# A change to a kernel

A Trainium2 kernel in raw Bass. Each change is traced through the code before it is run; then its result is given, and at the end why.

## The inputs

From the reference program:

~~~python
kernel_name = 'mk_early_fusion_embed_d1_tok_img768_r4_4c2aba'
~~~

The reference program's inputs, by name, type and shape:

~~~text
x: float32 [16, 3, 112, 112]
x_txt: int32 [16, 128]
L0_tok_W: float32 [192, 768]
L0_tok_b: float32 [192]
L0_txt_color_W: float32 [4, 64]
L0_txt_shape_W: float32 [4, 64]
L0_txt_quantity_W: float32 [4, 64]
L0_txt_special_W: float32 [6, 192]
L0_attn_w_qkv: float32 [576, 192]
L0_attn_w_out: float32 [192, 192]
L0_attn_b_out: float32 [192]
L0_ffn_w1: float32 [192, 96]
L0_ffn_b1: float32 [96]
L0_ffn_w2: float32 [96, 8]
L0_ffn_b2: float32 [8]
L0_ffn_down_w: float32 [8, 192, 256]
L0_ffn_down_b: float32 [8, 256]
L0_ffn_up_w: float32 [8, 256, 192]
L0_ffn_gamma: float32 [192]
L0_ffn_beta: float32 [192]
~~~

## The kernel

This version passes the check below. Parts that the changes do not touch are left out, as marked.

~~~python
from contextlib import ExitStack
import numpy as np
import concourse.bass as bass
# ... lines 4 to 9 stand in the diff
AX_X = mybir.AxisListType.X
B = 16
NI, NT = 49, 128
N = NI + NT
T = B * N
C = 192
CP = C // 2
H, D = 12, 16
NUM = N // 4
KP = 6
NPATCH = B * NI
VOC = 70
E, ED = 8, 256
LN_EPS = 1e-5
GATE_EPS = 1e-8
BLK = 472
NBLK = T // BLK
TT = 118
SUB = BLK // TT
TPAD = T + 16
QW = 192
REST = N - 128
PW = 64 + REST
UNITS = 3
PAIRS = H // 2
NPAIR = B * PAIRS
PER = 2 * PAIRS
NIT = NPAIR // PER
GROUPS = PAIRS // 2
T0W = 128 + PW + 128
# ... lines 40 to 48 stand in the diff
def pair_steps(first, last):
    return range(-2 if first else 0, PER + (DRAIN if last else 0))
def looped(eng, body):
    body(0, True, False)
    with eng.Fori(1, NIT - 1, 1) as it:
        body(it, False, False)
# ... lines 55 to 108 stand in the diff
        q_st, k_st, o = [None] * 2, [None] * 2, 0
        for u in range(2):
            q_st[u], o = carve(area_a, o, [128, H, QW], BF16)
            k_st[u], o = carve(area_a, o, [128, H, N], BF16)
        part, o = [None] * 2, 0
        rest = [None] * 2
# ... lines 115 to 128 stand in the diff
        n_mv = sb("n_mv", [TT, NTILE, 2])
        n_var = sb("n_var", [TT, NTILE])
        n_rstd = sb("n_rstd", [TT, NTILE])
        hn_b = [sb(f"hn_b{u}", [CP, 2, QW]) for u in range(2)]
# ... lines 133 to 152 stand in the diff
        expl = sb("expl", [TT, NTILE, E])
        kept = sb("kept", [TT, NTILE, E])
        sum_k = sb("sum_k", [TT, NTILE])
        sum_e = sb("sum_e", [TT, NTILE])
        gate = sb("gate", [TT, NTILE, E])
        gate_b = sb("gate_b", [TT, SUB, E])
        stats = sb("stats", [TT, SUB, 6])
# ... lines 160 to 166 stand in the diff
        onehot_done, embed_mm, embed_img, embed_txt = (sem(n) for n in
            ("onehot_done", "embed_mm", "embed_img", "embed_txt"))
        h_tp, n_stat, n_mv_done, n_var_done, n_rstd_done, xn_done, xn_tp, hn_done, h2_out, h2b_done = (
            sem(n) for n in ("h_tp", "n_stat", "n_mv_done", "n_var_done", "n_rstd_done", "xn_done", "xn_tp",
                             "hn_done", "h2_out", "h2b_done"))
        qk_mm, part_a, rest_a, part_b, part_c, pad_stored = (sem(n) for n in
            ("qk_mm", "part_a", "rest_a", "part_b", "part_c", "pad_stored"))
        parts_stored = [sem(f"parts_stored{u}") for u in range(2)]
        hnb_in = [sem(f"hnb_in{u}") for u in range(2)]
        stack_in = [sem(f"stack_in{u}") for u in range(2)]
        s_mm_b, s_mm, max_b, max_done, exp1_b, exp1_a, rsum_done, att_done, tr_mm, exp2_done, pv_mm = (sem(n) for n in
            ("s_mm_b", "s_mm", "max_b", "max_done", "exp1_b", "exp1_a", "rsum_done", "att_done", "tr_mm", "exp2_done", "pv_mm"))
        v_mm, v_out, o_out, sum2_tp, rsum2_done, rep_done, rsum2_tp, onorm_done, proj_mm, h_added = (sem(n) for n in
            ("v_mm", "v_out", "o_out", "sum2_tp", "rsum2_done", "rep_done", "rsum2_tp", "onorm_done", "proj_mm", "h_added"))
        g1_mm, g1_done, logit_mm, logit_done, route_dve, route_exp = (sem(n) for n in
            ("g1_mm", "g1_done", "logit_mm", "logit_done", "route_dve", "route_exp"))
        down_mm, z_done, up_mm, acc_done = (sem(n) for n in
            ("down_mm", "z_done", "up_mm", "acc_done"))
# ... lines 185 to 252 stand in the diff
            sp.dma_start(out_v[:, 0:SUB, :], y_out[:]).then_inc(y_stored, 16)
            with sp.Fori(1, NBLK, 1) as i:
                sp.wait_ge(y_done, i + 1)
                sp.dma_start(out_v[:, bass.ds(i * SUB, SUB), :], y_out[:]).then_inc(y_stored, 16)
            sp.wait_ge(y_stored, 16 * NBLK)
# ... lines 258 to 263 stand in the diff
                    for k in range(KP):
# ... lines 265 to 314 stand in the diff
                def scores(k):
                    h, u = 2 * (k % PAIRS), k // PAIRS % 2
                    if k % PAIRS == 0:
                        pe.wait_ge(stack_in[u], it * 256 + 256 * (k // PAIRS // 2 + 1))
                    wait(pe, exp1_b, PER * it + k)
                    for e in range(2):
                        last = mm(bank[2][64 * e:64 * e + 64, 0:N], q_st[u][:, h + e, 128:QW],
# ... lines 322 to 386 left out
                for s in pair_steps(first, last_it):
# ... lines 388 to 396 left out
                        sums_back((s - 4) // 2)
                    if s % PAIRS == 5 and live((s + 1) // PAIRS, PAIRS):
                        v_proj((s + 1) // PAIRS)
# ... lines 400 to 421 stand in the diff
                    for half in range(2):
# ... lines 423 to 432 stand in the diff
                        pe.wait_ge(acc_done, E * i + e - 1)
                    for s in range(SUB):
                        for half in range(2):
                            last = mm(bank[4 + 2 * (e % 2) + s // 2][0:TT, C * (s % 2):C * (s % 2) + C],
                                      z[e % 2][:, half, TT * s:TT * s + TT], w_up[:, 2 * e + half, :],
                                      start=(half == 0), stop=(half == 1))
                    last.then_inc(up_mm, 1)
# ... lines 440 to 447 left out
        @block.scalar
        def _(act):
            fn = nc.scalar.activation
# ... lines 451 to 481 stand in the diff
                        act.wait_ge(rest_a, q + 1)
                        fn(part[u][:, 3 + t, :], rest[u][:, t, :], ACT.Copy).then_inc(part_b, 1)
            def attention(it, first, last_it):
                def live(k, unit=1):
                    return (not first or k >= 0) and (not last_it or k < PER // unit)
                def exp1(k, units):
                    src = [bank[k % 2][:, 0:N], bank[k % 2][:, N:2 * N], bank[2][:, 0:N]]
                    for w in units:
                        ins = fn(e1[k % 2][:, w, :], src[w], ACT.Exp, bias=neg_max[k % 2][:, w:w + 1],
# ... lines 491 to 509 left out
                for s in pair_steps(first, last_it):
# ... lines 511 to 514 left out
                    if live(s + 2):
                        act.wait_ge(max_b, PER * it + s + 3)
# ... lines 517 to 519 left out
                    if live(s + 2):
                        act.wait_ge(max_done, PER * it + s + 3)
                        exp1(s + 2, (0, 1)).then_inc(exp1_a, 1)
# ... lines 523 to 536 stand in the diff
                        act.wait_ge(down_mm, 2 * E * i + 2 * e + half + 1)
                        if half == 0 and not (first and e < 2):
                            act.wait_ge(up_mm, E * i + e - 1)
                        fn(z[e % 2][:, half, :], bank[(2 * e + half) % 4][:, 0:BLK], ACT.Gelu,
                           bias=down_b[:, 2 * e + half:2 * e + half + 1]).then_inc(z_done, 1)
# ... lines 542 to 545 left out
        def _(dve):
# ... lines 547 to 554 left out
            dve.wait_ge(zeroed, 1)
            for u in range(2):
# ... lines 557 to 612 stand in the diff
                def maxima(k):
                    dve.wait_ge(s_mm_b, PER * it + k + 1)
                    v.tensor_reduce(neg_max[k % 2][:, 2:3], bank[2][:, 0:N], AX_X, ALU.max, negate=True)\
                        .then_inc(max_b, 1)
                    dve.wait_ge(s_mm, PER * it + k + 1)
# ... lines 618 to 657 left out
            def logits(n):
                dve.wait_ge(logit_mm, n + 1)
# ... lines 660 to 669 stand in the diff
            flat = [TT, NTILE, E * E]
            v.tensor_reduce(top[:], logit[:], AX_X, ALU.max).then_inc(fin_dve, 1)
            v.tensor_tensor(cmp_ge, of_j, of_e, ALU.is_ge).then_inc(fin_dve, 1)
            v.tensor_tensor(cmp_gt[:], of_j, of_e, ALU.is_gt).then_inc(fin_dve, 1)
            dve.wait_ge(fin_dve, 1)
            v.tensor_tensor(shifted[:], logit[:], top[:].unsqueeze(2).to_broadcast([TT, NTILE, E]),
                            ALU.subtract).then_inc(route_dve, 1)
            dve.wait_ge(fin_dve, 3)
# ... lines 678 to 701 left out
            def experts(i, first):
# ... lines 703 to 730 left out
                v.tensor_tensor(acc, acc, gamma[:].unsqueeze(1).to_broadcast([TT, SUB, C]), ALU.mult)\
                    .then_inc(fin_dve, 1)
                dve.wait_ge(fin_dve, 15 + 3 * i)
                dve.wait_ge(h2b_done, 1)
                wait(dve, y_stored, 16 * i)
                v.tensor_tensor(y_out[:], acc, h2b[:, bass.ds(i * SUB, SUB), :], ALU.add).then_inc(y_done, 1)
            experts(0, True)
            with dve.Fori(1, NBLK, 1) as i:
                experts(i, False)
# ... lines 740 to 764 stand in the diff
                    wait(pool, rsum2_tp, PER // 2 * it + j)
                    g.tensor_tensor(rsum2_rep[:].rearrange("p c j d -> p (c j) d"),
# ... lines 767 to 775 stand in the diff
            def experts(i, first):
                pool.wait_ge(mv_done, i + 1)
                g.tensor_tensor(vy[:], mv[:, :, 1], eps[:].to_broadcast([TT, SUB]), ALU.add).then_inc(vy_done, 1)
# ... lines 779 to 784 left out
def constants():
    f = np.float32
    q = np.arange(128)
    k = np.arange(N)
    def mask(rows):
        return np.where((rows % NUM)[:, None] == (k % NUM)[None, :], f(0.5), f(1.0)).astype(f)
    pos = np.arange(NT, dtype=f)[:, None]
    inv = np.exp(-(np.arange(0, C, 2, dtype=f) / f(C)) * f(np.log(10000.0))).astype(f)
    ang = (pos * inv).astype(f)
    pe = np.stack([np.sin(ang), np.cos(ang)], axis=-1).reshape(NT, C).astype(f)
    scale = np.where(np.arange(2 * C) < C, f(D) ** f(-0.5), f(1.0)).astype(f)
    e = np.arange(E)
    return {
        "iota": np.arange(VOC, dtype=f)[:, None],
        "pe": pe.T.reshape(2, CP, NT).transpose(1, 0, 2),
        "eps": np.full((TT, 1), LN_EPS, f),
        "neg_half": np.full((128, 1), -0.5, f),
        "qk_scale": scale.reshape(3, 128).T,
        "ident": np.eye(128, dtype=f),
        "mask_a": mask(q),
        "mask_b": mask(128 + q % 64),
        "mask_r": np.roll(mask(q), REST, axis=1),
        "earlier": np.broadcast_to((e[None, :] < e[:, None]).astype(f), (TT, E, E)),
    }
def kernel(**inputs):
    import concourse.bacc as bacc
    from concourse.bass_utils import run_bass_kernel_spmd
    i = {k: np.asarray(v) for k, v in inputs.items()}
    def chunks(w):
# ... lines 814 to 819 stand in the diff
        "b_tok": i["L0_tok_b"].reshape(2, CP).T,
# ... lines 821 to 835 stand in the diff
    aps = {k: nc.dram_tensor(f"in_{k}", v.shape, mybir.dt.from_np(v.dtype), kind="ExternalInput").ap()
           for k, v in arrays.items()}
# ... lines 838 to 841 left out
~~~

## The check

Each version is built for the chip and then run in the instruction-level simulator with its race detector on. The run must end, and the outputs must be finite and agree with the reference within bounds. A version can fail by a data race, a semaphore race, a deadlock, NaN or inf, wrong values, a read of memory that it has not written, or a refusal by the build. The simulator fills memory that was never written with NaN and refuses most reads of bytes that still belong to an earlier tile.

## Change 1, to the kernel above

~~~diff
--- before.py
+++ after.py
@@ -4,6 +4,7 @@
 from concourse import mybir
 F32 = mybir.dt.float32
 BF16 = mybir.dt.bfloat16
+F32R = mybir.dt.float32r
 I32 = mybir.dt.int32
 ALU = mybir.AluOpType
 ACT = mybir.ActivationFunctionType
@@ -40,9 +41,19 @@
 AT1 = 192
 AT2 = AT1 + N
 ATW = AT2 + 192
+NTILE = NBLK * SUB
+F0, F1 = 128, C - 128
+WCHUNK = 256
 DRAIN = 5
 Q_PART = [0, 0, 0, 1, 1, 1, 2, 2]
 K_PART = [0, 1, 2, 0, 1, 2, 0, 1]
+EARLY = (("ident", (128, 128)), ("w_qk", (CP, 2, 2 * C)), ("qk_scale", (128, 3)),
+         ("neg_half", (128, 1)), ("eps", (TT, 1)))
+LATE = (("mask_a", (128, N)), ("mask_r", (128, N)), ("mask_b", (128, N)), ("w_v", (CP, 2, C)),
+        ("w_o", (128, GROUPS, C)), ("b_o", (CP, 2)), ("b1", (CP, 1)), ("w2", (CP, E)),
+        ("earlier", (TT, E, E)), ("down_b", (128, 2 * E)))
+def words(shape):
+    return int(np.prod(shape[1:]))
 def wait(eng, sem, value):
     if not (isinstance(value, int) and value <= 0):
         eng.wait_ge(sem, value)
@@ -55,54 +66,55 @@
     body(NIT - 1, False, True)
 def build(nc, a, out):
     with ExitStack() as ctx:
-        def sb(name, shape, dt=F32):
-            return ctx.enter_context(nc.sbuf_tensor(name, shape, dt))
+        def sb(name, shape, dt=F32, phase=ctx):
+            return phase.enter_context(nc.sbuf_tensor(name, shape, dt))
         def sem(name):
             return ctx.enter_context(nc.semaphore(name))
         bank = [ctx.enter_context(nc.psum_tensor(f"bank{i}", [128, 512], F32)) for i in range(8)]
         parts_dram = nc.dram_tensor("qk_parts", (3, 2 * C, TPAD), BF16).ap()
         hT = sb("hT", [CP, 2, T])
-        hn = sb("hn", [CP, 2, TPAD])
-        w_tok = sb("w_tok", [128, KP, C])
         b_tok = sb("b_tok", [CP, 2])
         table = sb("table", [VOC, C])
         iota = sb("iota", [VOC, 1])
         pe_sb = sb("pe_sb", [CP, 2, NT])
-        neg_half = sb("neg_half", [128, 1])
-        eps = sb("eps", [TT, 1])
         one = sb("one", [128, 1])
-        w_qk = sb("w_qk", [CP, 2, 2 * C])
-        qk_scale = sb("qk_scale", [128, 3])
-        w_v = sb("w_v", [CP, 2, C])
-        w_o = sb("w_o", [128, GROUPS, C])
-        b_o = sb("b_o", [CP, 2])
-        ident = sb("ident", [128, 128])
-        mask_a = sb("mask_a", [128, N])
-        mask_r = sb("mask_r", [128, N])
-        mask_b = sb("mask_b", [128, N])
-        w1 = sb("w1", [CP, 2, CP])
-        b1 = sb("b1", [CP, 1])
-        w2 = sb("w2", [CP, E])
+        early = sb("early", [128, sum(words(s) for _, s in EARLY)])
+        late = sb("late", [128, sum(words(s) for _, s in LATE)])
+        w1_hi = sb("w1_hi", [128, CP], F32R)
+        w1_lo = sb("w1_lo", [128, CP], F32R)
+        w1_1 = sb("w1_1", [128, CP], F32R)
         b2 = sb("b2", [TT, E])
-        earlier = sb("earlier", [TT, E, E])
-        down_b = sb("down_b", [128, 2 * E])
         gamma = sb("gamma", [TT, C])
         beta = sb("beta", [TT, C])
         zero = sb("zero", [128, 16], BF16)
-        area_a = sb("area_a", [128, 8960])
-        area_b = sb("area_b", [128, 7168])
         area_c = sb("area_c", [128, 7264])
+        with ExitStack() as until_attention:
+            area_b, area_h, area_a, area_d = (
+                sb(name, [128, size], phase=until_attention) for name, size in
+                (("area_b", 9216), ("area_h", 2 * TPAD), ("area_a", 8960), ("area_d", 5440)))
+        wd_hi, wd_lo, wd_1 = (sb(name, [128, E * ED], F32R) for name in ("wd_hi", "wd_lo", "wd_1"))
+        w_up = sb("w_up", [128, 2 * E, C])
+        x_hi, x_lo, x1_hi, x1_lo = (sb(name, [128, T], F32R) for name in ("x_hi", "x_lo", "x1_hi", "x1_lo"))
+        area_e = sb("area_e", [128, 9216 + 2 * TPAD + 8960 + 5440 - 9216 - 4 * T])
         def carve(area, at, shape, dt=F32):
             n = int(np.prod(shape[1:]))
-            words = n if dt is not BF16 else n // 2
-            v = area[0:shape[0], at:at + words]
+            size = n if dt is not BF16 else n // 2
+            v = area[0:shape[0], at:at + size]
             if dt is not F32:
                 v = v.bitcast(dt)
             names = ["x", "y", "z"][:len(shape) - 1]
             if len(names) > 1:
                 v = v.rearrange(f"p ({' '.join(names)}) -> p {' '.join(names)}",
                                 **dict(zip(names[1:], shape[2:])))
-            return v, at + words
+            return v, at + size
+        packed = {}
+        for area, fields in ((early, EARLY), (late, LATE)):
+            o = 0
+            for name, shape in fields:
+                packed[name], o = carve(area, o, list(shape))
+        (ident, w_qk, qk_scale, neg_half, eps, mask_a, mask_r, mask_b, w_v, w_o, b_o, b1, w2, earlier,
+         down_b) = (packed[name] for name, _ in EARLY + LATE)
+        hn, o = carve(area_h, 0, [CP, 2, TPAD])
         x_patch, o = carve(area_a, 0, [128, KP, NPATCH])
         tok_i, o = carve(area_a, o, [VOC, B * NT], I32)
         onehot, o = carve(area_a, o, [VOC, B * NT])
@@ -115,14 +127,21 @@
         for u in range(2):
             part[u], o = carve(area_b, o, [128, 9, BLK], BF16)
             rest[u], o = carve(area_b, o, [128, 3, BLK])
-        w_down, o = carve(area_b, 0, [CP, 2, E * ED])
-        w_up, o = carve(area_b, o, [128, 2 * E, C])
-        NTILE = NBLK * SUB
-        h2b, o = carve(area_a, 0, [TT, NTILE, C])
-        xn, o = carve(area_c, 0, [TT, NTILE, C])
+        wd_raw, o = carve(area_c, 0, [128, E * ED])
+        wd_1_raw, o = carve(area_c, o, [128, E * ED])
+        w1_raw, o = carve(area_c, o, [128, CP])
+        w1_1_raw, o = carve(area_c, o, [128, CP])
+        h2b, o = carve(area_e, 0, [TT, NTILE, C])
+        cmp_ge, o = carve(area_e, o, [TT, NTILE, E, E])
+        cmp_gt, _ = carve(area_e, o, [TT, NTILE, E, E])
         z = [None] * 2
         for u in range(2):
-            z[u], o = carve(area_c, o, [128, 2, BLK])
+            z[u], o = carve(area_e, o, [128, 2, BLK])
+        xn, o = carve(area_c, 0, [TT, NTILE, C])
+        w_tok, _ = carve(area_c, o, [128, KP, C])
+        xd = [None] * 2
+        for u in range(2):
+            xd[u], o = carve(area_c, o, [TT, SUB, 2 * F1])
         acc, o = carve(area_c, o, [TT, SUB, C])
         y_out = sb("y_out", [TT, SUB, C])
         n_stats = sb("n_stats", [TT, NTILE, 6])
@@ -133,20 +152,21 @@
         v_lo = [sb(f"v_lo{u}", [128, H, 2 * D]) for u in range(2)]
         v_hi = [sb(f"v_hi{u}", [128, H, 2 * D]) for u in range(2)]
         neg_max = [sb(f"neg_max{u}", [128, UNITS]) for u in range(2)]
-        e1 = [sb(f"e1_{u}", [128, UNITS, N]) for u in range(2)]
+        e1, att, p_lo, p_hi, o_norm, o = [None] * 2, [None] * 2, [None] * 4, [None] * 4, [None] * 2, 0
+        for u in range(2):
+            e1[u], o = carve(area_d, o, [128, UNITS, N])
+            att[u], o = carve(area_d, o, [128, ATW])
+            o_norm[u], o = carve(area_d, o, [128, GROUPS, N])
+        for u in range(4):
+            p_lo[u], o = carve(area_d, o, [128, T0W])
+            p_hi[u], o = carve(area_d, o, [128, N])
         sum1 = [sb(f"sum1_{u}", [128, UNITS]) for u in range(2)]
         rsum1 = [sb(f"rsum1_{u}", [128, UNITS]) for u in range(2)]
-        att = [sb(f"att{u}", [128, ATW]) for u in range(2)]
-        p_lo = [sb(f"p_lo{u}", [128, T0W]) for u in range(4)]
-        p_hi = [sb(f"p_hi{u}", [128, N]) for u in range(4)]
         o_raw = [sb(f"o_raw{u}", [128, N]) for u in range(2)]
         rsum2 = sb("rsum2", [128, 2, 4])
         rsum2_rep = sb("rsum2_rep", [128, 2, 4, 2 * D])
-        o_norm = [sb(f"o_norm{u}", [128, GROUPS, N]) for u in range(2)]
         g1 = [sb(f"g1_{u}", [CP, BLK]) for u in range(2)]
         logit = sb("logit", [TT, NBLK * SUB, E])
-        cmp_ge, _ = carve(area_c, NTILE * C, [TT, NTILE, E, E])
-        cmp_gt = sb("cmp_gt", [TT, NTILE, E, E])
         top = sb("top", [TT, NTILE])
         rank = sb("rank", [TT, NTILE, E])
         shifted = sb("shifted", [TT, NTILE, E])
@@ -160,7 +180,9 @@
         mv = sb("mv", [TT, SUB, 2])
         rstd_y = sb("rstd_y", [TT, SUB])
         vy = sb("vy", [TT, SUB])
-        patch_in, text_in, const_in = sem("patch_in"), sem("text_in"), sem("const_in")
+        patch_in, text_in, early_in, late_in = (sem(n) for n in ("patch_in", "text_in", "early_in", "late_in"))
+        w_hi_done, w_lo_done = sem("w_hi_done"), sem("w_lo_done")
+        x_lo_done = sem("x_lo_done")
         expert_w_in = sem("expert_w_in")
         preset = sem("preset")
         zeroed = sem("zeroed")
@@ -185,68 +207,76 @@
         gate_cp, fin_dve, stats_seen, mv_done, vy_done, rstdy_done, y_done, y_stored = (sem(n) for n in
             ("gate_cp", "fin_dve", "stats_seen", "mv_done", "vy_done", "rstdy_done", "y_done", "y_stored"))
         block = ctx.enter_context(nc.Block())
+        TXT_BANK = (4, 5, 7)
+        NWCHUNK = E * ED // WCHUNK
         IMG_BLKS, IMG_N = 2, NPATCH // 2
         TXT_BLKS, TXT_B = 4, 4
         def batches_before(tokens):
             return -(-tokens // N)
         def blk(t, n, width=BLK):
             return t[:, :, bass.ds(n * BLK, width)]
-        CONSTS = 25
+        TEXT_DMAS = 1 + 1 + 4 * (1 + 4 + 1) + 2
+        LATE_DMAS = 4
         @block.sync
         def _(sp):
             def load(dst, src, s):
                 sp.dma_start(dst, src).then_inc(s, 16)
-            load(w_tok[:], a["w_tok"], patch_in)
+            load(tok_i, a["tokens"].partition_broadcast(VOC), text_in)
+            load(iota[:], a["iota"], text_in)
+            for i in range(4):
+                load(table[16 * i:16 * i + 16, 0:64], a["color"][i, :].partition_broadcast(16), text_in)
+                for j in range(4):
+                    load(table[16 * j + i:16 * j + 16:4, 64:128], a["shape"], text_in)
+                load(table[i:64:4, 128:C], a["quantity"][i, :].partition_broadcast(16), text_in)
+            load(table[64:VOC, :], a["special"], text_in)
+            load(pe_sb[:], a["pe"], text_in)
+            load(w_tok, a["w_tok"], patch_in)
             load(b_tok[:], a["b_tok"], patch_in)
             for k in range(KP):
                 load(x_patch[:, k, :], a["x_patch"][:, k, :], patch_in)
-            load(tok_i, a["tokens"].partition_broadcast(VOC), text_in)
-            for i in range(4):
-                load(table[16 * i:16 * i + 16, 0:64], a["color"][i, :].partition_broadcast(16), text_in)
-            for i in range(16):
-                load(table[4 * i:4 * i + 4, 64:128], a["shape"][i % 4, :].partition_broadcast(4), text_in)
-                load(table[4 * i:4 * i + 4, 128:C], a["quantity"], text_in)
-            load(table[64:VOC, :], a["special"], text_in)
-            load(iota[:], a["iota"], text_in)
-            load(pe_sb[:], a["pe"], text_in)
-            for dst, name in ((neg_half, "neg_half"), (eps, "eps"), (w_qk, "w_qk"),
-                              (qk_scale, "qk_scale"), (w_v, "w_v"), (w_o, "w_o"), (b_o, "b_o"),
-                              (ident, "ident"), (mask_a, "mask_a"), (mask_b, "mask_b"), (mask_r, "mask_r"),
-                              (w1, "w1"),
-                              (b1, "b1"), (w2, "w2"), (earlier, "earlier"), (down_b, "down_b")):
-                load(dst[:], a[name], const_in)
-            load(b2[:], a["b2"].partition_broadcast(TT), const_in)
-            load(gamma[:], a["gamma"].partition_broadcast(TT), const_in)
-            load(beta[:], a["beta"].partition_broadcast(TT), const_in)
+            load(early[:], a["early"], early_in)
+            load(late[:], a["late"], late_in)
+            load(b2[:], a["b2"].partition_broadcast(TT), late_in)
+            load(gamma[:], a["gamma"].partition_broadcast(TT), late_in)
+            load(beta[:], a["beta"].partition_broadcast(TT), late_in)
             sp.wait_ge(preset, 1)
             for t in range(9):
                 load(parts_dram[t // 3, 128 * (t % 3):128 * (t % 3) + 128, T:TPAD], zero[:], pad_stored)
+            def stacks(u, tok):
+                for s in range(8):
+                    rows = slice(16 * s, 16 * s + 16)
+                    load(q_st[u][rows], parts_dram[Q_PART[s], 0:C, bass.ds(tok, QW)]
+                         .rearrange("(h d) n -> d h n", d=D), stack_in[u])
+                    load(k_st[u][rows], parts_dram[K_PART[s], C:2 * C, bass.ds(tok, N)]
+                         .rearrange("(h d) n -> d h n", d=D), stack_in[u])
             for n in range(NBLK):
                 sp.wait_ge(part_c, 3 * n + 3)
                 for k in range(3):
                     load(parts_dram[k, :, n * BLK:(n + 1) * BLK].rearrange("(t p) n -> p t n", p=128),
                          part[n % 2][:, 3 * k:3 * k + 3, :], parts_stored[n % 2])
-            sp.wait_ge(hn_done, NBLK)
+                if n == 1:
+                    sp.wait_ge(parts_stored[0], 48)
+                if n in (1, 2):
+                    load(hn_b[n - 1][:], hn[:, :, (n - 1) * N:(n - 1) * N + QW], hnb_in[n - 1])
+                    stacks(n - 1, (n - 1) * N)
             for u in range(2):
                 sp.wait_ge(parts_stored[u], 48 * NBLK // 2)
             sp.wait_ge(pad_stored, 16 * 9)
-            sp.wait_ge(embed_txt, 2 * TXT_BLKS)
-            sp.wait_ge(embed_img, 2 * IMG_BLKS)
+            sp.wait_ge(hn_done, NBLK)
+            sp.wait_ge(xn_tp, NBLK)
+            for dst, name in ((wd_raw, "wd_0"), (wd_1_raw[0:F1], "wd_1"), (wd_1_raw[F1:], "wd_1"),
+                              (w1_raw, "w1_0"), (w1_1_raw[0:F1], "w1_1"), (w1_1_raw[F1:], "w1_1"),
+                              (w_up[:], "w_up")):
+                load(dst, a[name], expert_w_in)
             def loads(it, first, last):
                 for u in range(2):
+                    if first:
+                        continue
                     tok = it * (2 * N) + u * N
                     wait(sp, v_mm, 2 * it + u - 1)
                     wait(sp, s_mm, PER * it + PAIRS * (u - 1))
                     load(hn_b[u][:], hn[:, :, bass.ds(tok, QW)], hnb_in[u])
-                    for s in range(8):
-                        rows = slice(16 * s, 16 * s + 16)
-                        load(q_st[u][rows], parts_dram[Q_PART[s], 0:C, bass.ds(tok, QW)]
-                             .rearrange("(h d) n -> d h n", d=D), stack_in[u])
-                        load(k_st[u][rows], parts_dram[K_PART[s], C:2 * C, bass.ds(tok, N)]
-                             .rearrange("(h d) n -> d h n", d=D), stack_in[u])
-                if first:
-                    load(w_down, a["w_down"], expert_w_in)
-                    load(w_up, a["w_up"], expert_w_in)
+                    stacks(u, tok)
             looped(sp, loads)
             out_v = out.rearrange("(t p) c -> p t c", p=TT)
             sp.wait_ge(y_done, 1)
@@ -258,6 +288,14 @@
         @block.tensor
         def _(pe):
             mm, tp = nc.tensor.matmul, nc.tensor.transpose
+            for i in range(TXT_BLKS):
+                pe.wait_ge(onehot_done, i + 1)
+                for m in range(2):
+                    q = 2 * i + m
+                    if q >= 3:
+                        pe.wait_ge(embed_txt, q - 2)
+                    mm(bank[TXT_BANK[q % 3]][0:CP, 0:512], table[:, CP * m:CP * m + CP],
+                       onehot[:, 512 * i:512 * i + 512], start=True, stop=True).then_inc(embed_mm, 1)
             pe.wait_ge(patch_in, 16 * (2 + KP))
             for i in range(IMG_BLKS):
                 for m in range(2):
@@ -265,50 +303,56 @@
                         last = mm(bank[2 * i + m][0:CP, 0:IMG_N], w_tok[:, k, CP * m:CP * m + CP],
                                   x_patch[:, k, IMG_N * i:IMG_N * (i + 1)], start=(k == 0), stop=(k == KP - 1))
                     last.then_inc(embed_mm, 1)
-            pe.wait_ge(text_in, 16 * (1 + 4 + 32 + 3))
-            pe.wait_ge(onehot_done, 1)
-            for i in range(TXT_BLKS):
-                for m in range(2):
-                    q = 2 * i + m
-                    if q >= 3:
-                        pe.wait_ge(embed_txt, q - 2)
-                    mm(bank[4 + q % 3][0:CP, 0:512], table[:, CP * m:CP * m + CP],
-                       onehot[:, 512 * i:512 * i + 512], start=True, stop=True).then_inc(embed_mm, 1)
-            def norm(base, n):
-                for u in range(2):
+            def norm_in(base, n):
+                u = n % 2
+                if base:
+                    pe.wait_ge(h_added, batches_before((n + 1) * BLK))
+                else:
+                    pe.wait_ge(embed_img, 2 * IMG_BLKS)
+                    pe.wait_ge(embed_txt, 2 * TXT_BLKS)
+                if n >= 2:
+                    pe.wait_ge(hn_done, base + n - 1)
                     if base:
-                        pe.wait_ge(h_added, batches_before((n + u + 1) * BLK))
-                    else:
-                        pe.wait_ge(embed_img, 2 * IMG_BLKS)
-                        pe.wait_ge(embed_txt, 2 * TXT_BLKS)
-                    for s in range(SUB):
-                        t = SUB * (n + u) + s
-                        for c in range(2):
-                            last = tp(bank[2 * u + s // 2][0:TT, C * (s % 2) + CP * c:][:, 0:CP],
-                                      hT[:, c, TT * t:TT * t + TT], ident[0:CP, 0:CP])
-                    last.then_inc(h_tp, 1)
-                for u in range(2):
-                    pe.wait_ge(xn_done, base + n + u + 1)
-                    if base:
-                        pe.wait_ge(h2_out, n + u + 1)
-                    for s in range(SUB):
-                        for c in range(2):
-                            last = tp(bank[2 * u + c][0:CP, TT * s:TT * s + TT],
-                                      xn[:, SUB * (n + u) + s, CP * c:CP * c + CP], ident[0:TT, 0:TT])
-                    last.then_inc(xn_tp, 1)
-            pe.wait_ge(const_in, 16 * 19)
-            for n in range(0, NBLK, 2):
-                norm(0, n)
-                for u in range(2):
-                    pe.wait_ge(hn_done, n + u + 1)
+                        pe.wait_ge(x_lo_done, n - 1)
+                for s in range(SUB):
+                    t = SUB * n + s
+                    for c in range(2):
+                        last = tp(bank[2 * u + s // 2][0:TT, C * (s % 2) + CP * c:][:, 0:CP],
+                                  hT[:, c, TT * t:TT * t + TT], ident[0:CP, 0:CP])
+                last.then_inc(h_tp, 1)
+            def norm_out(base, n):
+                u = n % 2
+                pe.wait_ge(xn_done, base + n + 1)
+                if base:
+                    pe.wait_ge(h2_out, n + 1)
+                for s in range(SUB):
+                    for c in range(2):
+                        if base:
+                            src = xn[:, SUB * n + s, 0:F0] if c == 0 else xd[u][:, s, :]
+                        else:
+                            src = xn[:, SUB * n + s, CP * c:CP * c + CP]
+                        last = tp(bank[2 * u + c][0:src.shape[-1], TT * s:TT * s + TT], src, ident[0:TT, 0:TT])
+                last.then_inc(xn_tp, 1)
+            pe.wait_ge(early_in, 16)
+            norm_in(0, 0)
+            norm_in(0, 1)
+            for n in range(NBLK + 1):
+                if n < NBLK:
+                    norm_out(0, n)
+                if n >= 1:
+                    pe.wait_ge(hn_done, n)
                     for t in range(3):
-                        q = 3 * (n + u) + t
+                        q = 3 * (n - 1) + t
                         if q >= 3:
                             pe.wait_ge(rest_a, q - 2)
                         for c in range(2):
                             last = mm(bank[4 + t][:, 0:BLK], w_qk[:, c, 128 * t:128 * t + 128],
-                                      hn[:, c, (n + u) * BLK:(n + u + 1) * BLK], start=(c == 0), stop=(c == 1))
+                                      hn[:, c, (n - 1) * BLK:n * BLK], start=(c == 0), stop=(c == 1))
                         last.then_inc(qk_mm, 1)
+                if n + 2 < NBLK:
+                    norm_in(0, n + 2)
+            pe.wait_ge(late_in, 16 * LATE_DMAS)
+            pe.wait_ge(rest_a, 3 * NBLK)
             def attention(it, first, last_it):
                 def live(k, unit=1):
                     return (not first or k >= 0) and (not last_it or k < PER // unit)
@@ -400,22 +444,32 @@
                     if s % PAIRS == 3 and live((s - 9) // PAIRS, PAIRS):
                         out_proj((s - 9) // PAIRS)
             looped(pe, attention)
-            for n in range(0, NBLK, 2):
-                norm(NBLK, n)
-                for u in range(2):
-                    pe.wait_ge(hn_done, NBLK + n + u + 1)
-                    for c in range(2):
-                        last = mm(bank[4 + u][0:CP, 0:BLK], w1[:, c, :], hn[:, c, (n + u) * BLK:(n + u + 1) * BLK],
-                                  start=(c == 0), stop=(c == 1))
-                    last.then_inc(g1_mm, 1)
-                for u in range(2):
-                    pe.wait_ge(g1_done, n + u + 1)
-                    wait(pe, logit_done, n + u)
+            def split_products(dst, cols, w_hi, w_lo, w_1, tokens):
+                pairs = ((w_hi, x_hi), (w_lo, x_hi), (w_hi, x_lo), (w_1, x1_hi), (w_1, x1_lo))
+                for n, (w, x) in enumerate(pairs):
+                    last = mm(dst, w[:, cols], x[:, tokens], start=(n == 0), stop=(n == len(pairs) - 1))
+                return last
+            norm_in(NBLK, 0)
+            norm_in(NBLK, 1)
+            pe.wait_ge(w_lo_done, 2 * NWCHUNK + 2)
+            for n in range(NBLK + 2):
+                if n < NBLK:
+                    norm_out(NBLK, n)
+                if n >= 2:
+                    pe.wait_ge(g1_done, n - 1)
+                    wait(pe, logit_done, n - 2)
                     for s in range(SUB):
-                        last = mm(bank[6][0:TT, E * s:E * s + E], g1[u][:, TT * s:TT * s + TT], w2[:],
+                        last = mm(bank[6][0:TT, E * s:E * s + E], g1[(n - 1) % 2][:, TT * s:TT * s + TT], w2,
                                   start=True, stop=True)
                     last.then_inc(logit_mm, 1)
-            pe.wait_ge(expert_w_in, 32)
+                if 1 <= n <= NBLK:
+                    pe.wait_ge(hn_done, NBLK + n)
+                    pe.wait_ge(x_lo_done, n)
+                    split_products(bank[4 + (n - 1) % 2][0:CP, 0:BLK], slice(0, CP), w1_hi, w1_lo, w1_1,
+                                   slice((n - 1) * BLK, n * BLK)).then_inc(g1_mm, 1)
+                if n + 2 < NBLK:
+                    norm_in(NBLK, n + 2)
+            pe.wait_ge(expert_w_in, 16 * 7)
             pe.wait_ge(logit_done, NBLK)
             def experts(i, first):
                 def down(e):
@@ -423,10 +477,9 @@
                         q = 2 * e + half
                         if not (first and q < 4):
                             pe.wait_ge(z_done, 2 * E * i + q - 3)
-                        for c in range(2):
-                            last = mm(bank[q % 4][:, 0:BLK], w_down[:, c, ED * e + 128 * half:][:, 0:128],
-                                      hn[:, c, bass.ds(i * BLK, BLK)], start=(c == 0), stop=(c == 1))
-                        last.then_inc(down_mm, 1)
+                        at = ED * e + 128 * half
+                        split_products(bank[q % 4][:, 0:BLK], slice(at, at + 128), wd_hi, wd_lo, wd_1,
+                                       bass.ds(i * BLK, BLK)).then_inc(down_mm, 1)
                 def up(e):
                     pe.wait_ge(z_done, 2 * E * i + 2 * e + 2)
                     if not (first and e < 2):
@@ -451,31 +504,28 @@
             act.wait_ge(patch_in, 16 * (2 + KP))
             for i in range(IMG_BLKS):
                 for m in range(2):
-                    act.wait_ge(embed_mm, 2 * i + m + 1)
+                    act.wait_ge(embed_mm, 2 * TXT_BLKS + 2 * i + m + 1)
                     dst = hT[:, m, i * 8 * N:(i + 1) * 8 * N].rearrange("p (b n) -> p b n", n=N)[:, :, 0:NI]
                     fn(dst, bank[2 * i + m][0:CP, 0:IMG_N].rearrange("p (b n) -> p b n", n=NI), ACT.Identity,
                        bias=b_tok[:, m:m + 1]).then_inc(embed_img, 1)
-            def norm(base, n):
-                if base:
-                    for u in range(2):
-                        act.wait_ge(n_stat, base + n + u + 1)
-                        for s in range(0, SUB, 2):
-                            ins = fn(h2b[:, SUB * (n + u) + s:SUB * (n + u) + s + 2, :],
-                                     bank[2 * u + s // 2][0:TT, 0:2 * C], ACT.Copy)
-                        ins.then_inc(h2_out, 1)
-                for u in range(2):
-                    act.wait_ge(xn_tp, base + n + u + 1)
+            def residual(n):
+                act.wait_ge(n_stat, NBLK + n + 1)
+                for s in range(0, SUB, 2):
+                    ins = fn(h2b[:, SUB * n + s:SUB * n + s + 2, :], bank[2 * (n % 2) + s // 2][0:TT, 0:2 * C], ACT.Copy)
+                ins.then_inc(h2_out, 1)
+            act.wait_ge(early_in, 16)
+            for n in range(NBLK + 1):
+                if n < NBLK:
+                    act.wait_ge(xn_tp, n + 1)
                     for c in range(2):
-                        ins = fn(hn[:, c, (n + u) * BLK:(n + u + 1) * BLK], bank[2 * u + c][0:CP, 0:BLK], ACT.Copy)
+                        ins = fn(hn[:, c, n * BLK:(n + 1) * BLK], bank[2 * (n % 2) + c][0:CP, 0:BLK], ACT.Copy)
                     ins.then_inc(hn_done, 1)
-            act.wait_ge(const_in, 16 * 19)
-            for n in range(0, NBLK, 2):
-                norm(0, n)
-                for u in range(2):
-                    if n >= 2:
-                        act.wait_ge(parts_stored[u], 24 * n)
+                if n >= 1:
+                    u = (n - 1) % 2
+                    if n >= 3:
+                        act.wait_ge(parts_stored[u], 48 * ((n - 1) // 2))
                     for t in range(3):
-                        q = 3 * (n + u) + t
+                        q = 3 * (n - 1) + t
                         act.wait_ge(qk_mm, q + 1)
                         fn(part[u][:, t, :], bank[4 + t][:, 0:BLK], ACT.Copy,
                            scale=qk_scale[:, t:t + 1]).then_inc(part_a, 1)
@@ -523,14 +573,21 @@
             looped(act, attention)
             for u in range(2):
                 act.wait_ge(hnb_in[u], 16 * B // 2)
-            for n in range(0, NBLK, 2):
-                norm(NBLK, n)
-                for u in range(2):
-                    act.wait_ge(g1_mm, n + u + 1)
-                    fn(g1[u][:], bank[4 + u][0:CP, 0:BLK], ACT.Gelu, bias=b1[:]).then_inc(g1_done, 1)
+            residual(0)
+            for n in range(NBLK + 1):
+                if n < NBLK:
+                    act.wait_ge(xn_tp, NBLK + n + 1)
+                    for c, dst in enumerate((x_hi, x1_hi)):
+                        ins = fn(dst[:, n * BLK:(n + 1) * BLK], bank[2 * (n % 2) + c][:, 0:BLK], ACT.Copy)
+                    ins.then_inc(hn_done, 1)
+                if n + 1 < NBLK:
+                    residual(n + 1)
+                if n >= 1:
+                    act.wait_ge(g1_mm, n)
+                    fn(g1[n % 2][:], bank[4 + (n - 1) % 2][0:CP, 0:BLK], ACT.Gelu, bias=b1).then_inc(g1_done, 1)
             act.wait_ge(route_dve, 1)
             fn(expl[:], shifted[:], ACT.Exp).then_inc(route_exp, 1)
-            act.wait_ge(fin_dve, 5)
+            act.wait_ge(fin_dve, 6)
             def experts(i, first):
                 for e in range(E):
                     for half in range(2):
@@ -557,56 +614,63 @@
                 for e in range(2):
                     v.memset(v_hi[u][64 * e:64 * e + REST, e::2, D:2 * D], 1.0)
             v.memset(zero[:], 0.0).then_inc(preset, 1)
-            dve.wait_ge(text_in, 16 * (1 + 4 + 32 + 3))
-            v.tensor_scalar(onehot, tok_i, float(VOC - 1), iota[:, 0:1], ALU.min, ALU.is_equal)\
-                .then_inc(onehot_done, 1)
+            dve.wait_ge(text_in, 16 * TEXT_DMAS)
+            for i in range(TXT_BLKS):
+                cols = slice(512 * i, 512 * i + 512)
+                v.tensor_scalar(onehot[:, cols], tok_i[:, cols], float(VOC - 1), iota[:, 0:1], ALU.min, ALU.is_equal)\
+                    .then_inc(onehot_done, 1)
             for i in range(TXT_BLKS):
                 for m in range(2):
                     q = 2 * i + m
-                    dve.wait_ge(embed_mm, 2 * IMG_BLKS + q + 1)
+                    dve.wait_ge(embed_mm, q + 1)
                     dst = hT[:, m, i * TXT_B * N:(i + 1) * TXT_B * N].rearrange("p (b n) -> p b n", n=N)[:, :, NI:N]
                     v.scalar_tensor_tensor(
-                        out=dst, in0=bank[4 + q % 3][0:CP, :].rearrange("p (b n) -> p b n", n=NT),
+                        out=dst, in0=bank[TXT_BANK[q % 3]][0:CP, :].rearrange("p (b n) -> p b n", n=NT),
                         scalar=float(C) ** 0.5, in1=pe_sb[:, m, :].unsqueeze(1).to_broadcast([CP, TXT_B, NT]),
                         op0=ALU.mult, op1=ALU.add).then_inc(embed_txt, 1)
-            def norm(base, n):
-                for u in range(2):
-                    k = base + n + u + 1
-                    t0 = SUB * (n + u)
-                    dve.wait_ge(h_tp, k)
-                    for s in range(SUB):
-                        ins = v.bn_stats(n_stats[:, t0 + s, :],
-                                         bank[2 * u + s // 2][0:TT, C * (s % 2):C * (s % 2) + C])
-                    ins.then_inc(n_stat, 1)
-                    dve.wait_ge(n_stat, k)
-                    for s in range(SUB):
-                        ins = v.bn_aggr(n_mv[:, t0 + s, :], n_stats[:, t0 + s, :])
-                    ins.then_inc(n_mv_done, 1)
-                for u in range(2):
-                    k = base + n + u + 1
-                    dve.wait_ge(n_rstd_done, k)
+            def statistics(base, n):
+                k, t0 = base + n + 1, SUB * n
+                dve.wait_ge(h_tp, k)
+                for s in range(SUB):
+                    ins = v.bn_stats(n_stats[:, t0 + s, :],
+                                     bank[2 * (n % 2) + s // 2][0:TT, C * (s % 2):C * (s % 2) + C])
+                ins.then_inc(n_stat, 1)
+                dve.wait_ge(n_stat, k)
+                for s in range(SUB):
+                    ins = v.bn_aggr(n_mv[:, t0 + s, :], n_stats[:, t0 + s, :])
+                ins.then_inc(n_mv_done, 1)
+            def normalised(base, n):
+                dve.wait_ge(n_rstd_done, base + n + 1)
+                if base:
+                    dve.wait_ge(h2_out, n + 1)
+                    wait(dve, xn_tp, base + n - 1 if n >= 2 else 0)
+                for s in range(SUB):
+                    t = SUB * n + s
+                    src = bank[2 * (n % 2) + s // 2][0:TT, C * (s % 2):C * (s % 2) + C]
                     if base:
-                        dve.wait_ge(h2_out, n + u + 1)
-                    for s in range(SUB):
-                        t = SUB * (n + u) + s
-                        ins = v.tensor_scalar(xn[:, t, :], bank[2 * u + s // 2][0:TT, C * (s % 2):C * (s % 2) + C],
-                                              n_mv[:, t, 0:1], n_rstd[:, t:t + 1], ALU.subtract, ALU.mult)
-                    ins.then_inc(xn_done, 1)
-            dve.wait_ge(const_in, 16 * 19)
-            dve.wait_ge(embed_img, 2 * IMG_BLKS)
-            dve.wait_ge(embed_txt, 2 * TXT_BLKS)
-            def split(n):
-                for t in range(3):
-                    dve.wait_ge(part_a, 3 * n + t + 1)
-                    if n >= 2 and t == 0:
-                        dve.wait_ge(part_c, 3 * (n - 1))
-                    v.scalar_tensor_tensor(
-                        out=rest[n % 2][:, t, :], in0=bank[4 + t][:, 0:BLK], scalar=qk_scale[:, t:t + 1],
-                        in1=part[n % 2][:, t, :], op0=ALU.mult, op1=ALU.subtract).then_inc(rest_a, 1)
-            for n in range(0, NBLK, 2):
-                norm(0, n)
-                split(n)
-                split(n + 1)
+                        v.tensor_scalar(xd[n % 2][:, s, :].rearrange("p (r f) -> p r f", r=2),
+                                        src[:, F0:C].unsqueeze(1).to_broadcast([TT, 2, F1]),
+                                        n_mv[:, t, 0:1], n_rstd[:, t:t + 1], ALU.subtract, ALU.mult)
+                    ins = v.tensor_scalar(xn[:, t, :], src, n_mv[:, t, 0:1], n_rstd[:, t:t + 1],
+                                          ALU.subtract, ALU.mult)
+                ins.then_inc(xn_done, 1)
+            dve.wait_ge(early_in, 16)
+            statistics(0, 0)
+            for n in range(NBLK + 1):
+                if n < NBLK:
+                    normalised(0, n)
+                if n + 1 < NBLK:
+                    statistics(0, n + 1)
+                if n >= 1:
+                    u = (n - 1) % 2
+                    for t in range(3):
+                        dve.wait_ge(part_a, 3 * (n - 1) + t + 1)
+                        if n >= 3 and t == 0:
+                            dve.wait_ge(part_c, 3 * (n - 2))
+                        v.scalar_tensor_tensor(
+                            out=rest[u][:, t, :], in0=bank[4 + t][:, 0:BLK], scalar=qk_scale[:, t:t + 1],
+                            in1=part[u][:, t, :], op0=ALU.mult, op1=ALU.subtract).then_inc(rest_a, 1)
+            dve.wait_ge(late_in, 16 * LATE_DMAS)
             def attention(it, first, last_it):
                 def live(k, unit=1):
                     return (not first or k >= 0) and (not last_it or k < PER // unit)
@@ -660,10 +724,21 @@
                 v.tensor_tensor(logit[:, SUB * n:SUB * n + SUB, :],
                                 bank[6][0:TT, 0:SUB * E].rearrange("p (s e) -> p s e", e=E),
                                 b2[:].unsqueeze(1).to_broadcast([TT, SUB, E]), ALU.add).then_inc(logit_done, 1)
-            for n in range(0, NBLK, 2):
-                norm(NBLK, n)
-                logits(n)
-                logits(n + 1)
+            statistics(NBLK, 0)
+            for n in range(NBLK + 2):
+                if n < NBLK:
+                    normalised(NBLK, n)
+                if n + 1 < NBLK:
+                    statistics(NBLK, n + 1)
+                if n < NBLK:
+                    dve.wait_ge(hn_done, NBLK + n + 1)
+                    cols = slice(n * BLK, (n + 1) * BLK)
+                    for c, (lo, hi) in enumerate(((x_lo, x_hi), (x1_lo, x1_hi))):
+                        ins = v.tensor_tensor(lo[:, cols], bank[2 * (n % 2) + c][:, 0:BLK], hi[:, cols].bitcast(F32),
+                                              ALU.subtract)
+                    ins.then_inc(x_lo_done, 1)
+                if n >= 2:
+                    logits(n - 2)
             dve.wait_ge(logit_done, NBLK)
             of_e = logit[:].unsqueeze(3).to_broadcast([TT, NTILE, E, E])
             of_j = logit[:].unsqueeze(2).to_broadcast([TT, NTILE, E, E])
@@ -740,25 +815,41 @@
         @block.gpsimd
         def _(pool):
             g = nc.gpsimd
-            def norm(base, n):
-                for u in range(2):
-                    k = base + n + u + 1
-                    t = slice(SUB * (n + u), SUB * (n + u + 1))
-                    pool.wait_ge(n_mv_done, k)
-                    g.tensor_tensor(n_var[:, t], n_mv[:, t, 1], eps[:].to_broadcast([TT, SUB]), ALU.add)\
-                        .then_inc(n_var_done, 1)
-                    pool.wait_ge(n_var_done, k)
-                    g.tensor_tensor(n_rstd[:, t], n_var[:, t], neg_half[0:TT, :].to_broadcast([TT, SUB]), ALU.pow)\
-                        .then_inc(n_rstd_done, 1)
+            def deviation(base, n):
+                k, t = base + n + 1, slice(SUB * n, SUB * n + SUB)
+                pool.wait_ge(n_mv_done, k)
+                g.tensor_tensor(n_var[:, t], n_mv[:, t, 1], eps.to_broadcast([TT, SUB]), ALU.add)\
+                    .then_inc(n_var_done, 1)
+                pool.wait_ge(n_var_done, k)
+                g.tensor_tensor(n_rstd[:, t], n_var[:, t], neg_half[0:TT, :].to_broadcast([TT, SUB]), ALU.pow)\
+                    .then_inc(n_rstd_done, 1)
             pool.wait_ge(preset, 1)
-            pool.wait_ge(const_in, 16 * 19)
-            for n in range(0, NBLK, 2):
-                norm(0, n)
-                for u in range(2):
+            pool.wait_ge(early_in, 16)
+            deviation(0, 0)
+            for n in range(NBLK + 1):
+                if n + 1 < NBLK:
+                    deviation(0, n + 1)
+                if n >= 1:
+                    u = (n - 1) % 2
                     for t in range(3):
-                        pool.wait_ge(part_b, 3 * (n + u) + t + 1)
+                        pool.wait_ge(part_b, 3 * (n - 1) + t + 1)
                         g.tensor_tensor(part[u][:, 6 + t, :], rest[u][:, t, :], part[u][:, 3 + t, :],
                                         ALU.subtract).then_inc(part_c, 1)
+            def split_weights(n, hi, lo, raw, hi_lo, raw_1):
+                ones = one[:].to_broadcast([128, raw.shape[-1]])
+                g.tensor_tensor(hi, raw, ones, ALU.mult).then_inc(w_hi_done, 1)
+                g.tensor_tensor(hi_lo, raw_1, ones, ALU.mult).then_inc(w_hi_done, 1)
+                pool.wait_ge(w_hi_done, 2 * n + 1)
+                g.tensor_tensor(lo, raw, hi.bitcast(F32), ALU.subtract).then_inc(w_lo_done, 1)
+                pool.wait_ge(w_lo_done, 2 * n + 1)
+                g.tensor_tensor(hi_lo[F1:], raw_1[F1:], hi_lo[F1:].bitcast(F32), ALU.subtract).then_inc(w_lo_done, 1)
+                pool.wait_ge(w_lo_done, 2 * n + 2)
+            def split_chunk(n):
+                if n < NWCHUNK:
+                    c = slice(WCHUNK * n, WCHUNK * (n + 1))
+                    split_weights(n, wd_hi[:, c], wd_lo[:, c], wd_raw[:, c], wd_1[:, c], wd_1_raw[:, c])
+                elif n == NWCHUNK:
+                    split_weights(n, w1_hi[:], w1_lo[:], w1_raw, w1_1[:], w1_1_raw)
             def attention(it, first, last_it):
                 for j in range(PER // 2):
                     pool.wait_ge(rsum2_done, PER // 2 * it + j + 1)
@@ -767,9 +858,15 @@
                                     rsum2[:].rearrange("p c j -> p (c j)").unsqueeze(2).to_broadcast([128, 8, 2 * D]),
                                     one[:].unsqueeze(2).to_broadcast([128, 8, 2 * D]), ALU.mult)\
                         .then_inc(rep_done, 1)
+                    if first:
+                        if j == 0:
+                            pool.wait_ge(expert_w_in, 16 * 7)
+                        split_chunk(j)
+                    if last_it:
+                        split_chunk(PER // 2 + j)
             looped(pool, attention)
-            for n in range(0, NBLK, 2):
-                norm(NBLK, n)
+            for n in range(NBLK):
+                deviation(NBLK, n)
             pool.wait_ge(h2_out, NBLK)
             g.tensor_tensor(h2b, h2b, beta[:].unsqueeze(1).to_broadcast([TT, NTILE, C]), ALU.add)\
                 .then_inc(h2b_done, 1)
@@ -814,6 +911,20 @@
         return w.reshape(2, CP, -1).transpose(1, 0, 2)
     w_o = np.zeros((4, 32, GROUPS, C), np.float32)
     w_o[:, :D] = i["L0_attn_w_out"].T.reshape(GROUPS, 4, D, C).transpose(1, 2, 0, 3)
+    w_down = i["L0_ffn_down_w"].transpose(1, 0, 2).reshape(C, E * ED)
+    fields = {
+        "w_qk": chunks(i["L0_attn_w_qkv"][:2 * C].T), "w_v": chunks(i["L0_attn_w_qkv"][2 * C:].T),
+        "w_o": w_o, "b_o": i["L0_attn_b_out"].reshape(2, CP).T, "b1": i["L0_ffn_b1"].reshape(CP, 1),
+        "w2": i["L0_ffn_w2"], "down_b": i["L0_ffn_down_b"].reshape(2 * E, 128).T,
+        **constants(),
+    }
+    def packed(names):
+        out = np.zeros((128, sum(words(s) for _, s in names)), np.float32)
+        at = 0
+        for name, shape in names:
+            out[:shape[0], at:at + words(shape)] = fields[name].reshape(shape[0], -1)
+            at += words(shape)
+        return out
     arrays = {
         "x_patch": i["x"].reshape(B, 3, 7, 2, 8, 7, 16).transpose(4, 6, 1, 3, 0, 2, 5).reshape(128, KP, NPATCH),
         "w_tok": i["L0_tok_W"].reshape(C, 2, 8, 16, 3).transpose(2, 3, 4, 1, 0).reshape(128, KP, C),
@@ -821,15 +932,12 @@
         "tokens": i["x_txt"].reshape(B * NT),
         "color": i["L0_txt_color_W"], "shape": i["L0_txt_shape_W"],
         "quantity": i["L0_txt_quantity_W"], "special": i["L0_txt_special_W"],
-        "w_qk": chunks(i["L0_attn_w_qkv"][:2 * C].T), "w_v": chunks(i["L0_attn_w_qkv"][2 * C:].T),
-        "w_o": w_o.reshape(128, GROUPS, C), "b_o": i["L0_attn_b_out"].reshape(2, CP).T,
-        "w1": chunks(i["L0_ffn_w1"]), "b1": i["L0_ffn_b1"].reshape(CP, 1),
-        "w2": i["L0_ffn_w2"], "b2": i["L0_ffn_b2"],
-        "w_down": i["L0_ffn_down_w"].reshape(E, 2, CP, ED).transpose(2, 1, 0, 3).reshape(CP, 2, E * ED),
-        "down_b": i["L0_ffn_down_b"].reshape(2 * E, 128).T,
+        "w1_0": i["L0_ffn_w1"][:F0], "w1_1": i["L0_ffn_w1"][F0:], "b2": i["L0_ffn_b2"],
+        "wd_0": w_down[:F0], "wd_1": w_down[F0:],
         "w_up": i["L0_ffn_up_w"].reshape(2 * E, 128, C).transpose(1, 0, 2),
         "gamma": i["L0_ffn_gamma"], "beta": i["L0_ffn_beta"],
-        **constants(),
+        "iota": fields["iota"], "pe": fields["pe"],
+        "early": packed(EARLY), "late": packed(LATE),
     }
     arrays = {k: np.ascontiguousarray(v) for k, v in arrays.items()}
     nc = bacc.Bacc("TRN2", target_bir_lowering=False, num_devices=1)
~~~

### Trace

1. Hunks in order.
   - Header: F32R, NTILE, F0=128, F1=64, WCHUNK=256, EARLY/LATE packing.
   - Storage: `area_b`, `area_h`, `area_a`, `area_d` are released, and `wd_*`, `w_up`, `x_*`, `area_e` take their bytes. `area_c` now holds raw weights, `xn`, `w_tok`, `xd`, `acc`. The attention buffers move to `area_d`.
   - Semaphores: `early_in`, `late_in`, `w_hi_done`, `w_lo_done`, `x_lo_done`.
   - SP: text loads first, the first stacks loaded early, seven expert loads.
   - PE: text before image, banks 4/5/7, one-block norm pipeline, five-product F32R matmuls.
   - ACT, DVE, Pool: matching pipelines, with weight splitting in Pool attention.
   - Host: packed arrays.

2. Does the build have room? T=2832, TPAD=2848. The four areas are 9216+5696+8960+5440=29312 words. The replacements are 3·2048+3072+4·2832+8768=29312, the same. Other words: `hT` 5664; small embed tensors 452; `early` 901; `late` 1582; w1 parts 288; `b2`, `gamma`, `beta`, `zero` 400; `area_c` 7264; `y_out` 768; norm statistics 240; `hn_b` 768; `v_*` 1536; `neg_max` and sums 18; `o_raw` 354; `rsum2*` 264; `g1` 944; `logit` 192; routing and final statistics 1104. The total is 52051 words, 208204 bytes. The Trainium skill's SBUF page gives about 208 KiB usable. The about 4,600 bytes left cover small rounding per tensor.

3. Do the carves fit? `area_a`: 4704+2048+2048=8800 of 8960. `area_b`: 2·3540=7080 of 9216. `area_d`: 2·(531+561+531)+4·(369+177)=5430 of 5440. `area_e`: h2b to 4608, `cmp_ge` to 6144, z to 8032, `cmp_gt` to 7680, of 8768. `area_c`: xn to 4608, xd to 5632, acc to 6400; raw weights end at 4288. All fit.

4. DMA counts. Text: tok, iota, 4·6, special, pe = 28 = `TEXT_DMAS`. Late: 4. Patch: 2+6. Expert: 7, awaited as 16·7. Table row 16j+4m+i gets shape[m] and quantity[i], as before. ACT never waits on `late_in`; does it read `b1` early? Its read follows `g1_mm`, issued by PE after `late_in`, so it is ordered. Pool's `beta` read follows `h2_out`, behind DVE's late wait.

5. Embedding. PE text q=3 reuses bank 4 after `embed_txt` 1, and DVE waits `embed_mm` q+1. ACT waits 8+2i+m+1, matching text first. Image uses banks 0–3. No cycle.

6. First norm phase, first trips. PE fills banks 0,1 and 2,3. DVE takes `statistics(0,0)`, then `normalised(0,0)` after `n_rstd_done` 1. `norm_out(0,0)` waits `xn_done` 1, then ACT raises `hn_done` to 1. `norm_in(0,2)` waits exactly `hn_done` 1 before rewriting banks 0,1. DVE at n=1 takes statistics 2, then the split of block 0; PE at n=2 needs `rest_a` 1..3, supplied there. Middle trip n=3: ACT writes part[0] after `parts_stored[0]` 48 (block 0), and DVE writes rest[0] after `part_c` 3. Last trip n=6: block 5 uses u=1, ACT waits 48·2=96, blocks 1 and 3 stored. Pool's `deviation(0,n+1)` precedes its parts work, while DVE's statistics n+1 precedes its split, so neither circles.

7. Early stacks: can a DMA overwrite a live `x_patch`, or read unstored parts? At n=1 SP has `part_c` 6, which lies behind `qk_mm`, `hn_done` and `embed_img`, so patch reads are over. It waits `parts_stored[0]` 48, with only block 0's stores then issued on it. Stack 0 reads tokens 0..191 and stack 1 reads 177..368, both inside block 0. `hn` columns are covered by `hn_done` 2. Each stack adds 16·16=256, as `scores` expects. The `first` skip replaces exactly one load per u; the `hnb_in` total stays 8·16=128.

8. Raw weights over `xn`: SP waits `xn_tp` NBLK, so phase-one reads are over. It waits both `parts_stored` at 144 before `w_up` enters old `area_b`; Pool writes `wd_*` only after `expert_w_in` 112. Does phase two rewrite `xn` before the split has read it? Chunks 0..5 run in the first body and 6,7,8 in the last. Each ends with a wait on `w_lo_done` 2n+2, and DVE's first `xn` write needs `n_rstd_done` 7 from Pool afterwards. Closed.

9. Inside `split_weights`: `w_hi_done` 2n+1 guards `hi`. The Trainium skill (GPSIMD) warns that different Q7 cores can run apart between consecutive instructions. Here `hi_lo` is older than the `lo` whose completion is awaited at 2n+1. The in-place half then starts at partition 64. The final count, 9·2=18, equals PE's `2 * NWCHUNK + 2`.

10. Arithmetic: w_hi·x_hi+w_lo·x_hi+w_hi·x_lo covers features 0..127. For the last 64, `w_1` holds hi above and lo below, and `xd` duplicates the features, so two products give (hi+lo)(x_hi+x_lo). Transposes produce 128 rows each, so every row of `x1_*` is written. F32R operands are written as F32R by ACT, DVE and Pool. Host rows and reshapes agree.

11. Second phase overlays. `x_hi` overwrites `hn`: ACT has `hnb_in` 128 for both. `x1_*` overwrites q/k stacks, consumed by PE before its `xn_tp`. `h2b` reaches `area_d` words 0..1279, behind `n_stat` ← `h_tp` ← the finished PE attention, which consumed att and o_norm; DVE, which raises `n_stat`, has consumed e1.

12. Second phase pipeline. n=0: residual 0 gives `h2_out` 1; DVE normalises; PE transposes; ACT raises `hn_done` to 7; DVE subtracts and raises `x_lo_done` to 1; `norm_in(6,2)` waits both. Could ACT and DVE meet in a bank? DVE reads it after `hn_done`, and `normalised` waits `h2_out`. `xd[0]` at n=2 waits `xn_tp` 7. g1: ACT at n=1 writes g1[1] from bank 4; PE at n=2 reads g1[(2-1)%2]=g1[1]. Its rewrite at n=3 follows `g1_mm` 3, issued after that logit read. Bank 4 at PE n=3 follows `g1_done` 2. Bank 6 at n=3 waits `logit_done` 1, given by DVE at n=2. Last: n=7 waits `g1_done` 6 and `logit_done` 5, both supplied.

13. z now overlays `cmp_gt`, and ACT waits `fin_dve` 6 instead of 5. The lines holding increments 4 to 6 are left out, so this cannot be fully closed. The rise by one fits a last reader one step later.

14. Weighing: no printed line shows an unordered access, a short count or a cycle. The riskiest new access is DVE's `xn` write over the raw weights, closed by `pool.wait_ge(w_lo_done, 2 * n + 2)` before `deviation`. Left open are the unseen `fin_dve` lines and the narrow space margin. The forecast is a pass.

Verdict before the run: it passes the check (chance of passing: 80 in 100).

### Result

The version passed the check.

## Why change 1 passed

A near version read memory that it had not written, or went out of bounds:

~~~text
RuntimeError: Attempt to read data for sbuf tensor g1_0 (id: 56) accessed memory that's uninitialized
~~~

From that version to this one:

~~~diff
--- before.py
+++ after.py
@@ -460,5 +460,5 @@
                     wait(pe, logit_done, n - 2)
                     for s in range(SUB):
-                        last = mm(bank[6][0:TT, E * s:E * s + E], g1[n % 2][:, TT * s:TT * s + TT], w2,
+                        last = mm(bank[6][0:TT, E * s:E * s + E], g1[(n - 1) % 2][:, TT * s:TT * s + TT], w2,
                                   start=True, stop=True)
                     last.then_inc(logit_mm, 1)
~~~

The fragile place is the one-block skew of `g1` between ACT and PE. ACT's loop at n=1 waits `g1_mm` 1 and writes block 0's gate activations to `g1[n % 2]`, which is `g1[1]`, raising `g1_done` to 1. PE uses that block only at its own n=2, after `pe.wait_ge(g1_done, n - 1)`. The wait counts blocks and does not name a buffer, so the index must match: `g1[(n - 1) % 2][:, TT * s:TT * s + TT]` gives `g1[1]`.

The near version differs only there, with `g1[n % 2]`. At n=2 it reads `g1[0]`. ACT writes `g1[0]` first at its n=2, after `act.wait_ge(g1_mm, n)`. PE raises `g1_mm` to 2 in the same n=2 body, after the logit matmuls. No schedule can have filled `g1[0]`, and the message names `g1_0` as uninitialized.

Reuse is also ordered. ACT rewrites `g1[1]` at n=3 after `g1_mm` 3, whose matmuls PE issues after the n=2 logit reads; the Trainium skill's TensorE page says matmuls start and complete in program order.

The deciding rule is that a read guarded by a wait must name a buffer that the awaited increment shows to be filled. The indices come from the code, the refusal of unwritten bytes from the message.

On a chip. No chip run of this version is shown, and a pass in the simulator leaves that open.

The trace in hindsight. The forecast was right. Step 12 decided it: it followed `g1[1]` from ACT's n=1 to PE's n=2 with `g1[(2-1)%2]=g1[1]`, the exact place of the near fault, and then checked the rewrite at n=3. Recounted and correct: 52051 words and about 4,600 bytes left, 28 text loads, 256 per stack, 128 on `hnb_in`, 18 on `w_lo_done`, and h2b reaching `area_d` words 0..1279. Step 13 rested on left-out lines, and its "fits a last reader one step later" is a guess; the pass settles only that the checker found no fault with `fin_dve` 6. The result also settles step 2's doubt about space.

To carry over. When a loop is re-pipelined so that producer and consumer handle a block at different values of n, write out the double-buffer index on both sides for the first trip and check that the awaited count belongs to that same buffer.
